# A change to a kernel

A Trainium2 kernel in Tile. Each change is traced through the code before it is run; then its result is given, and at the end why.

## The inputs

The reference program's inputs, by name, type and shape:

~~~text
L0_attn_x: float32 [2, 2048, 256]
L0_attn_Wq: float32 [256, 128]
L0_attn_Wk: float32 [256, 128]
L0_attn_Wv: float32 [256, 128]
L0_attn_Wo: float32 [128, 256]
L0_ffn_v_first: float32 [4, 512, 256]
L0_ffn_capital_shares: float32 [3]
L0_ffn_ln1_w: float32 [256]
L0_ffn_ln1_b: float32 [256]
L0_ffn_ln2_w: float32 [256]
L0_ffn_ln2_b: float32 [256]
L0_ffn_Wr: float32 [256, 256]
L0_ffn_Wv: float32 [256, 256]
L0_ffn_Wo: float32 [256, 256]
L0_ffn_Ws: float32 [256, 256]
L0_ffn_K_rwkv: float32 [2, 256, 1024]
L0_ffn_V_rwkv: float32 [2, 1024, 256]
L0_ffn_conf_rwkv: float32 [2, 256]
L0_ffn_W1: float32 [256, 256]
L0_ffn_W2: float32 [256, 256]
L0_ffn_W3: float32 [256, 256]
L0_ffn_conf_trans: float32 [256]
L0_ffn_w_diff: float32 [256]
L0_ffn_W_aff: float32 [256, 3]
L0_ffn_W_bridge: float32 [256, 256]
~~~

## The kernel

This version passes the check below. Parts that the changes do not touch are left out, as marked.

~~~python
from contextlib import ExitStack
import concourse.bass as bass
import concourse.tile as tile
from concourse import mybir
from concourse.masks import make_causal_mask, make_identity
from concourse._compat import with_exitstack
F32 = mybir.dt.float32
I32 = mybir.dt.int32
AF = mybir.ActivationFunctionType
ALU = mybir.AluOpType
AX = mybir.AxisListType
PSUM = bass.MemoryType.PSUM
DRAM = bass.MemoryType.DRAM
P = 128
C = 256
KC = C // P
H = 1024
HC = H // P
E = 3
DK = 128
TB = 4
TG = TB * P
RT = 2 * E + 1
RC = 32
RG = 8
YN, HN, XR, ID, WT, RW = 0, C, 2 * C, 3 * C, 3 * C + 1, 3 * C + 2
EPS = 1e-5
CONF_EPS = 1e-6
MASK = -1e30
# ... lines 30 to 37 stand in the diff
def run(steps):
    for _ in steps:
        pass
def chain(*parts):
    for steps in parts:
        yield from steps
def advance(steps, n):
    for _ in range(n):
        next(steps, None)
def interleave(main, side, every, steps=1):
    for n, _ in enumerate(main):
        if n % every == every - 1:
            advance(side, steps)
    run(side)
@with_exitstack
def kernel_body(ctx: ExitStack, tc: tile.TileContext, a: dict, out: bass.AP):
    nc = tc.nc
    x_in = a["x"].flatten_outer_dims()
    out = out.flatten_outer_dims()
    B, T, _ = a["x"].shape
    NT = x_in.shape[0]
# ... lines 59 to 69 stand in the diff
    wpool = ctx.enter_context(tc.tile_pool(name="weights", bufs=1))
    small = ctx.enter_context(tc.tile_pool(name="small", bufs=4))
    sort_pool = ctx.enter_context(tc.tile_pool(name="sort", bufs=2))
    p_mm = ctx.enter_context(tc.tile_pool(name="p_mm", bufs=6, space=PSUM))
    p_tp = ctx.enter_context(tc.tile_pool(name="p_tp", bufs=2, space=PSUM))
    dram = ctx.enter_context(tc.tile_pool(name="dram", bufs=1, space=DRAM))
    ident = const.tile([P, P], F32, name="ident")
    make_identity(nc, ident)
    causal = const.tile([P, P], F32, name="causal")
    make_causal_mask(nc, causal, mask_val=MASK)
    mhalf = const.tile([P, 2, TB], F32, name="mhalf")
    nc.gpsimd.memset(mhalf, -0.5)
    ones = const.tile([P, P], F32, name="ones")
    nc.gpsimd.memset(ones, 1.0)
    before = const.tile([P, P], F32, name="before")
# ... lines 85 to 115 stand in the diff
                ins,
                w.name,
# ... lines 118 to 127 stand in the diff
    w_v = load(wpool, "w_v", a["Wv"], KC, C, nc.scalar)
    nc.scalar.dma_start(lnp, a["ln_params"])
    w_o = load(wpool, "w_o", a["Wo"], KC, C, nc.scalar)
    w_s2 = wpool.tile([P, KC, C], F32, name="w_s2", tag="w_s2")
    later = {}
    def load_later():
        nc.sync.dma_start(shares, a["shares"])
        for name, key in (("w_1", "W1"), ("w_3", "W3")):
            later[name] = load(wpool, name, a[key], KC, C, nc.sync)
        for name in ("q", "k", "v"):
            later[f"wa_{name}"] = load(wpool, f"wa_{name}", a[f"attn_W{name}"], KC, DK, nc.sync)
        later["wa_o"] = wpool.tile([P, C], F32, name="wa_o", tag="wa_o")
        nc.sync.dma_start(later["wa_o"], a["attn_Wo"])
# ... lines 141 to 152 left out
        ps = p_tp.tile([P, 2, KC], F32, name="ps_b", tag="tp")
# ... lines 154 to 185 left out
        ps = p_tp.tile([P, KC, RT], F32, name="ps_rg", tag="tp")
# ... lines 187 to 235 left out
    def apply_norm(dst, src, mv, r, on_dve):
        shift = small.tile([P, TB], F32, name="shift")
# ... lines 238 to 252 left out
    def normalize(dst, src):
        mv = moments(src)
        ve = plus_eps(mv)
        apply_norm(dst, src, mv, inverse_root(ve, root_guess(ve, 1), 1)[:, 0, :], TB // 2)
    def transposed(src, c):
        ps = p_tp.tile([P, TG], F32, name="ps_t", tag="tp")
        for t in range(TB):
            nc.tensor.transpose(ps[:, t * P : (t + 1) * P], src[:, t, c * P : (c + 1) * P], ident)
        return ps
    def affine(dst, ps, ln, c):
        j = 2 * KC * ln + c
# ... lines 264 to 266 left out
    def project(w, m, src_t):
        ps = p_mm.tile([P, TG], F32, name="ps_p", tag="mm")
        for k in range(KC):
            nc.tensor.matmul(
                ps, lhsT=w[:, k, m * P : (m + 1) * P], rhs=src_t[:, k, :], start=k == 0, stop=k == KC - 1
# ... lines 272 to 278 stand in the diff
        def start(self):
            seg, n = self.seg, self.n
            self.x = seg["x"][n]
            self.mv = moments(self.x)
            self.ve = plus_eps(self.mv)
            nc.vector.tensor_scalar(
                self.ve[:, 1, :], self.mv[:, :, 1], 1.0 + EPS, EPS * EPS, ALU.mult, ALU.add
            )
            self.r0 = root_guess(self.ve, 2)
        def norm1(self, on_dve):
            seg, n = self.seg, self.n
            if n == len(seg["rows"]):
                seg["rows"].append(self.work.tile([P, TB, RW], F32, name="rows", bufs=seg["bufs"]))
            self.rows = seg["rows"][n]
            self.yn, self.hn, self.x_r = (self.rows[:, :, c : c + C] for c in (YN, HN, XR))
# ... lines 294 to 304 left out
        def r(self, m):
            ps_r = project(w_r, m, self.y_t)
            self.sig[m] = self.work.tile([P, TG], F32, name="sig", bufs=2)
# ... lines 308 to 318 left out
        def mix(self):
            for t0 in range(0, TB, 2):
# ... lines 321 to 331 left out
                for i in range(2):
                    t = t0 + i
                    nc.vector.scalar_tensor_tensor(
# ... lines 335 to 338 left out
                        ALU.mult,
                        ALU.add,
                    )
        def route(self, part):
            if part == 0:
                self.ps_c = p_tp.tile([P, P], F32, name="ps_rc", tag="tp")
            w, src = ((route_y, self.y_t), (route_g, self.gate_t))[part]
            for k in range(KC):
                for t in range(TB):
                    nc.tensor.matmul(
                        self.ps_c[t * RC : (t + 1) * RC, :],
                        lhsT=w[:, k, :],
                        rhs=src[:, k, t * P : (t + 1) * P],
                        start=part == 0 and k == 0,
                        stop=part == 1 and k == KC - 1,
# ... lines 354 to 363 stand in the diff
            self.ve = plus_eps(self.mv)
            self.r0 = root_guess(self.ve, 1)
            nc.vector.scalar_tensor_tensor(self.x_r, self.hn, 0.5, self.x, ALU.mult, ALU.add)
        def norm2(self):
            self.r2 = inverse_root(self.ve, self.r0, 1)[:, 0, :]
            apply_norm(self.hn, self.hn, self.mv, self.r2, 0)
        def logits(self):
            ps = p_tp.tile([P, TB, RC], F32, name="ps_route", tag="tp")
            nc.tensor.transpose(ps.rearrange("p t r -> p (t r)"), self.by_col, ident)
            logits = sort_pool.tile([P, TB, RT], F32, name="logits")
            nc.vector.tensor_mul(logits, ps[:, :, 0:RT], self.back.unsqueeze(2).to_broadcast([P, TB, RT]))
            nc.vector.tensor_add(logits, logits, ps[:, :, RG : RG + RT])
            nc.vector.tensor_mul(logits, logits, self.r2.unsqueeze(2).to_broadcast([P, TB, RT]))
            nc.vector.tensor_add(logits, logits, route_b.unsqueeze(1).to_broadcast([P, TB, RT]))
            self.by_kind = logits.rearrange("p t c -> p c t")
            self.conf = sort_pool.tile([P, E + 1, TB], F32, name="sig4")
            if self.by_exp:
                nc.scalar.activation(self.conf, self.by_kind[:, 0 : E + 1, :], AF.Exp, scale=-1.0)
                nc.vector.tensor_scalar_add(self.conf, self.conf, 1.0)
                nc.vector.reciprocal(self.conf, self.conf)
            else:
# ... lines 385 to 390 stand in the diff
            nc.vector.tensor_mul(bids, bids, self.conf[:, E : E + 1, :].to_broadcast([P, E, TB]))
            nc.vector.tensor_add(bids, bids, self.by_kind[:, E + 1 :, :])
            most = sort_pool.tile([P, 2, TB], F32, name="most")
            nc.vector.tensor_max(most, bids[:, 0:2, :], bids[:, 1:3, :])
            wins = self.wins = sort_pool.tile([P, E, TB], F32, name="wins")
            nc.vector.tensor_tensor(wins[:, 0, :], bids[:, 0, :], most[:, 1, :], ALU.is_ge)
            nc.vector.tensor_tensor(wins[:, 2, :], bids[:, 2, :], most[:, 0, :], ALU.is_gt)
            nc.vector.scalar_tensor_tensor(
                wins[:, 1, :], wins[:, 0, :], 1.0, wins[:, 2, :], ALU.is_lt, ALU.subtract
            )
            for t in range(TB):
                at = self.n * TB + t
                nc.vector.tensor_add(upto[:, :, at + 1], upto[:, :, at], wins[:, :, t])
        def rank(self):
            at = self.n * TB
# ... lines 406 to 410 left out
        def slot(self):
            won = sort_pool.tile([P, E, TB], F32, name="won")
            nc.vector.tensor_mul(won, self.conf[:, 0:E, :], self.wins)
            weight = sort_pool.tile([P, 2, TB], F32, name="weight")
            nc.vector.reduce_sum(weight[:, 0, :], won.rearrange("p e t -> p t e"), axis=AX.X)
            nc.vector.tensor_scalar_add(weight[:, 1, :], weight[:, 0, :], CONF_EPS)
            nc.vector.reciprocal(weight[:, 1, :], weight[:, 1, :])
            nc.vector.scalar_tensor_tensor(
                self.rows[:, :, WT], weight[:, 0, :], 0.5, weight[:, 1, :], ALU.mult, ALU.mult
            )
            slot = sort_pool.tile([P, E, TB], F32, name="slot")
            nc.vector.tensor_add(slot, self.ps_rank, first)
            nc.vector.tensor_mul(slot, slot, self.wins)
            self.slots = sort_pool.tile([P, TB], I32, name="slots")
            nc.vector.tensor_add(slot[:, 0, :], slot[:, 0, :], slot[:, 1, :])
            nc.vector.tensor_add(self.slots, slot[:, 0, :], slot[:, 2, :])
        def move(self):
            for t in range(TB):
# ... lines 429 to 435 stand in the diff
                    ).ins,
                )
    def moved(seg, ins):
# ... lines 439 to 495 stand in the diff
            return todo[i] if 0 <= i < len(todo) else None
        def move(group):
            group.move()
            on_move()
        todo[0].start()
        todo[0].norm1(TB // 2)
        yield
        todo[1].start()
        todo[0].columns()
        yield
        for m in range(KC):
            todo[0].r(m)
            yield
            todo[0].v(m)
            yield
        todo[1].norm1(0)
        for i, this in enumerate(todo):
            late, following, further = at(i - 1), at(i + 1), at(i + 2)
            if late and late.n == GB - 1:
                late = None
# ... lines 516 to 542 left out
            if following:
                following.r(1)
                yield
            if this.n == GB - 1:
                this.rank()
                this.slot()
                yield
                move(this)
                finish(this.seg)
                yield
            if further:
                further.start()
            if following:
                following.v(1)
                yield
# ... lines 558 to 583 stand in the diff
                        lhsT=w[:, k, (m0 + j) * P : (m0 + j + 1) * P],
                        rhs=cols[:, k, :],
                        start=k == 0,
# ... lines 587 to 595 stand in the diff
                        lhsT=src[:, j, i * P : (i + 1) * P],
                        rhs=w[:, j, :],
                        start=j == 0,
# ... lines 599 to 606 stand in the diff
                    rows[:, i, WT : WT + 1],
                    rows[:, i, XR : XR + C],
                    ALU.mult,
# ... lines 610 to 651 stand in the diff
                self.cols = columns(self.rows, HN, 1)
# ... lines 653 to 674 stand in the diff
            yield
            todo[1].load_rows()
            todo[0].columns()
            yield
            for i, block in enumerate(todo):
                if i + 1 < len(todo):
                    todo[i + 1].load_weights()
                if i + 2 < len(todo):
                    todo[i + 2].load_rows()
                yield from block.first()
                if i + 1 < len(todo):
                    todo[i + 1].columns()
                    yield
                yield from block.second()
        def in_turn(todo):
            for block in todo:
                block.load_rows()
                block.load_weights()
# ... lines 693 to 707 stand in the diff
        stat = work
        def qkv(made):
            q_t = work.tile([P, T], F32, name="q_t")
            k_t = work.tile([P, T], F32, name="k_t")
            v = work.tile([P, T // P, DK], F32, name="v")
            made.update(q_t=q_t, k_t=k_t, v=v)
            for n in range(GB):
                if n < len(normed):
                    xn = normed[n]
                else:
                    xn = work.tile([P, TB, C], F32, name="xn", bufs=2)
# ... lines 719 to 723 left out
                cols = slice(n * TG, (n + 1) * TG)
# ... lines 725 to 738 left out
        def scores(n, seq, probs):
            for i in range(TB):
# ... lines 741 to 758 left out
                shift = stat.tile([P, 1], F32, name="shift", bufs=6)
# ... lines 760 to 777 left out
        def values(n, seq, probs):
            ps_o = p_mm.tile([P, TG], F32, name="ps_o", tag="mm")
            blocks = (n + 1) * TB
            def keys_first(j):
                i0 = max(0, j - n * TB)
                ps = p_tp.tile([P, TG], F32, name="ps_pt", tag="tp")
                for i in range(i0, TB):
                    nc.tensor.transpose(
                        ps[:, i * P : (i + 1) * P], probs[i][0][:, j * P : (j + 1) * P], ident
                    )
                p_tr = work.tile([P, TG], F32, name="p_tr", bufs=3)
                if j % 2:
                    nc.scalar.copy(p_tr[:, i0 * P :], ps[:, i0 * P :])
                else:
                    nc.vector.tensor_copy(p_tr[:, i0 * P :], ps[:, i0 * P :])
                return p_tr, i0
            ahead = keys_first(0)
            for j in range(blocks):
                (p_tr, i0), ahead = ahead, keys_first(j + 1) if j + 1 < blocks else None
                nc.tensor.matmul(
                    ps_o[:, i0 * P :],
                    lhsT=seq["v"][:, j, :],
                    rhs=p_tr[:, i0 * P :],
                    start=j == 0,
                    stop=j == blocks - 1,
                )
                yield
            o_t = work.tile([P, TG], F32, name="o_t")
            nc.scalar.copy(o_t, ps_o)
            yield
            for t0 in range(0, TB, 2):
                ps = p_tp.tile([P, 2, C], F32, name="ps_out", tag="tp")
                for i in range(2):
                    t = t0 + i
                    nc.tensor.matmul(
                        ps[:, i, :], lhsT=o_t[:, t * P : (t + 1) * P], rhs=later["wa_o"], start=True, stop=True
                    )
                for i in range(2):
                    t = t0 + i
                    nc.vector.scalar_tensor_tensor(
                        x[n][:, t, :], ps[:, i, :], probs[t][1], x[n][:, t, :], ALU.mult, ALU.add
                    )
            yield
        seq, probs = {}, []
        yield from qkv(seq)
        yield from scores(0, seq, probs)
        for n in range(GB):
            following = []
            side = scores(n + 1, seq, following) if n + 1 < GB else iter(())
            for i, _ in enumerate(values(n, seq, probs)):
                if i % (n + 1) == n:
                    next(side, None)
                yield
            yield from side
            probs = following
    def pool(name, side):
        return tc.tile_pool(name=name, bufs=1, side=side, reuse_waits="tile")
    def until_placed(steps, seg):
# ... lines 836 to 842 stand in the diff
                return token_tiles(x_in, b * GB + n)
            for n in range(GB):
                fetch(front_pool, s0, n, x_of(0, n), GB + 2)
                if n == 1:
                    load_later()
            run(prepare(expert_pool))
            folding = fold_state(expert_pool)
# ... lines 850 to 859 stand in the diff
                if waiting:
                    n = waiting.pop(0)
                    fetch(front_pool, s1, n, x_of(1, n), GB + 2)
            following = front(front_pool, [s0, s1], on_move=next_x)
            with tc.manual_schedule(engines={nc.tensor.engine, nc.vector.engine, nc.scalar.engine}):
                run(until_placed(following, s0))
                run(folding)
                advance(following, AHEAD)
            def normed():
                for n in range(GB):
                    normalize(t0["rows"][n][:, :, YN : YN + C], t0["x"][n])
# ... lines 871 to 888 stand in the diff
            next(main)
        interleave(main, ahead(), 4)
# ... lines 891 to 908 stand in the diff
    import concourse.bacc as bacc
    from concourse.bass_utils import run_bass_kernel_spmd
    f = {n.removeprefix("L0_ffn_"): np.asarray(v) for n, v in inputs.items()}
    ln = np.stack([f["ln1_w"], f["ln1_b"], f["ln2_w"], f["ln2_b"]])
    given = {
        "x": f["L0_attn_x"],
        "ln_params": ln.reshape(4, KC, P).transpose(2, 0, 1).reshape(P, 4 * KC),
        "shares": np.broadcast_to(f["capital_shares"][None, :, None], (P, E, TB)),
        "route": np.concatenate(
            [
                f["conf_rwkv"].T,
# ... lines 920 to 923 left out
            axis=1,
# ... lines 925 to 943 left out
~~~

## The check

Each version is built for the chip and then run in the instruction-level simulator with its race detector on. The run must end, and the outputs must be finite and agree with the reference within bounds. A version can fail by a data race, a semaphore race, a deadlock, NaN or inf, wrong values, a read of memory that it has not written, or a refusal by the build. The simulator fills memory that was never written with NaN and refuses most reads of bytes that still belong to an earlier tile. Tile gives a tile its slot at its first write; tiles of one tag take their slots in the order in which the code first writes them, while other ready work may be reordered; a deadlock over slots is found when the kernel is built.

## Change 1, to the kernel above

~~~diff
--- before.py
+++ after.py
@@ -30,8 +30,8 @@
 ATTN_SCALE = DK ** -0.5
 BLK = 256
 NI = BLK // P
-RW_DONE = 6
-GT_DONE = 3
+RW_WHOLE, RW_REST = 4, 6
+GT_WHOLE, GT_REST = 2, 4
 AHEAD = 10
 def accumulate(*sizes):
     return [sum(sizes[: i + 1]) for i in range(len(sizes))]
@@ -59,11 +59,10 @@
     NG = NT // TG
     GB = T // TG
     ST = T // P
-    RW_MAX = T // BLK + 1
-    GT_MAX = T // BLK
-    REGION = T + BLK
-    BLANK = E * REGION
-    SLOTS = BLANK + BLK
+    SQ = E - 1
+    POS = NT // BLK + SQ
+    REGION = BLK + NT
+    SLOTS = E * REGION
     def token_tiles(t, g):
         return t[g * TG : (g + 1) * TG, :].rearrange("(t p) d -> p t d", p=P)
     const = ctx.enter_context(tc.tile_pool(name="const", bufs=1))
@@ -85,31 +84,40 @@
     nc.gpsimd.affine_select(
         before, ones, pattern=[[1, P]], compare_op=ALU.is_gt, fill=0.0, base=0, channel_multiplier=-1
     )
-    count = const.tile([P, RW_MAX], F32, name="count")
-    starts = const.tile([P, RW_MAX], F32, name="starts")
-    for n in range(RW_MAX):
+    count = const.tile([P, POS], F32, name="count")
+    starts = const.tile([P, POS], F32, name="starts")
+    for n in range(POS):
         nc.gpsimd.memset(count[:, n : n + 1], float(n))
         nc.gpsimd.memset(starts[:, n : n + 1], float(n * BLK))
+    spare = const.tile([P, E], F32, name="spare")
+    nc.gpsimd.memset(spare, float(P))
+    nc.gpsimd.memset(spare[:, SQ:], 0.0)
     ids = const.tile([P, B, ST], I32, name="ids")
     for b in range(B):
         nc.gpsimd.iota(ids[:, b, :], pattern=[[P, ST]], base=b * T, channel_multiplier=1)
+    row_of = const.tile([P, NI], F32, name="row_of")
+    nc.vector.tensor_copy(row_of, ids[:, 0, 0:NI])
     first = const.tile([P, E, TB], F32, name="first")
     for e in range(E):
-        nc.gpsimd.memset(first[:, e, :], float(e * REGION))
+        nc.gpsimd.memset(first[:, e, :], float(e * REGION + BLK))
     blank = const.tile([P, RW], F32, name="blank")
     nc.gpsimd.memset(blank, 0.0)
-    nc.gpsimd.memset(blank[:, ID : ID + 1].bitcast(I32), NT)
+    nc.gpsimd.memset(blank[:, ID : ID + 1], float(NT))
     lnp = const.tile([P, 4 * KC], F32, name="lnp")
     shares = const.tile([P, E, TB], F32, name="shares")
     def load(pool, name, ap, k, n, eng):
         t = pool.tile([P, k, n], F32, name=name, tag=name)
         eng.dma_start(t, ap.rearrange("(k p) n -> p k n", p=P))
         return t
-    def fetch(work, seg, n, src, bufs, after=()):
+    def fetch(work, seg, n, src, bufs, after=(), beside=None):
         rows = work.tile([P, TB, RW], F32, name="rows", bufs=bufs)
         seg["rows"].append(rows)
         seg["x"].append(rows[:, :, XR : XR + C])
-        wait_for(nc.sync.dma_start(seg["x"][n], src).ins, after)
+        ins = nc.sync.dma_start(seg["x"][n], src).ins
+        if beside is not None:
+            tc.declare_no_dep(ins, group=beside, reason="what may still come there has it fetched again")
+            tc.add_to_no_dep_group(beside, ins)
+        wait_for(ins, after)
     def wait_for(ins, writes):
         for w in writes:
             tc.add_manual_dep(
@@ -118,10 +126,10 @@
                 mybir.DependencyInfo(mybir.DependencyClass.Sync, mybir.DependencyReason.DATA),
                 reason="any of these may write what is read",
             )
-    by_slot = [dram.tile([SLOTS, RW], F32, name=f"by_slot{b}", tag=f"by_slot{b}") for b in range(B)]
-    x_mid = [dram.tile([T, C], F32, name=f"x_mid{b}", tag=f"x_mid{b}") for b in range(B)]
-    def slot_rows(b, slot, c=0):
-        return by_slot[b][bass.ds(slot, BLK), c:].rearrange("(i p) d -> p i d", p=P)
+    by_slot = dram.tile([SLOTS, RW], F32, name="by_slot", tag="by_slot")
+    x_mid = dram.tile([NT, C], F32, name="x_mid", tag="x_mid")
+    def slot_rows(slot, n, c=0):
+        return by_slot[bass.ds(slot, n * P), c:].rearrange("(i p) d -> p i d", p=P)
     def blank_rows(c=0):
         return blank[:, c:].unsqueeze(1).to_broadcast([P, NI, RW - c])
     w_r = load(wpool, "w_r", a["Wr"], KC, C, nc.scalar)
@@ -272,7 +280,7 @@
             )
         return ps
     groups = []
-    RW_AT, GT_AT, FILL_AT, MORE_AT, STEER = accumulate(RW_MAX, RW_MAX, GT_MAX, E, 1)
+    RW_AT, GT_AT, HALF_AT, MORE_AT, STEER = accumulate(POS, POS, POS, SQ, 1)
     class Group:
         def __init__(self, work, seg, n, by_exp):
             self.work, self.seg, self.n, self.by_exp = work, seg, n, by_exp
@@ -354,10 +362,10 @@
                     )
             if part == 0:
                 return
-            self.by_col = self.work.tile([P, P], F32, name="by_col", bufs=2)
+            self.by_col = self.work.tile([P, P], F32, name="by_col")
             nc.scalar.copy(self.by_col, self.ps_c)
             nc.scalar.copy(
-                self.rows[:, :, ID].bitcast(I32), self.seg["ids"][:, self.n * TB : (self.n + 1) * TB]
+                self.rows[:, :, ID], self.seg["ids"][:, self.n * TB : (self.n + 1) * TB]
             )
         def deviation(self):
             self.mv = moments(self.hn)
@@ -385,6 +393,8 @@
                 nc.scalar.activation(self.conf, self.by_kind[:, 0 : E + 1, :], AF.Sigmoid)
         def choose(self):
             upto = self.seg["upto"]
+            if self.n == 0 and self.seg["prior"] is not None:
+                nc.vector.tensor_copy(upto[:, :, 0], self.seg["prior"]["upto"][:, :, ST])
             conf = self.conf[:, 0:E, :]
             bids = sort_pool.tile([P, E, TB], F32, name="bids")
             nc.vector.tensor_mul(bids, conf, shares)
@@ -429,7 +439,7 @@
                 moved(
                     self.seg,
                     nc.gpsimd.indirect_dma_start(
-                        out=by_slot[self.seg["b"]],
+                        out=by_slot,
                         out_offset=bass.IndirectOffsetOnAxis(ap=self.slots[:, t : t + 1], axis=0),
                         in_=self.rows[:, t, :],
                         in_offset=None,
@@ -439,57 +449,134 @@
         tc.declare_no_dep(ins, group=seg["moves"], reason="each row has one writer")
         tc.add_to_no_dep_group(seg["moves"], ins)
         seg["moved"].append(ins)
-    def segment(b, numbers, bufs):
+    def segment(b, bufs, prior=None, waited=False):
         upto = sort_pool.tile([P, E, ST + 1], F32, name="upto")
-        nc.vector.memset(upto[:, :, 0], 0.0)
+        if prior is None:
+            nc.vector.memset(upto[:, :, 0], 0.0)
         groups.append(f"moves{b}_{len(groups)}")
         return {
-            "b": b, "ids": numbers, "bufs": bufs, "rows": [], "x": [], "upto": upto, "moved": [],
-            "moves": groups[-1],
+            "b": b, "ids": ids[:, b, :], "bufs": bufs, "rows": [], "x": [], "upto": upto, "moved": [],
+            "moves": groups[-1], "prior": prior, "waited": waited,
         }
     def finish(seg):
-        upto, b = seg["upto"], seg["b"]
         ps = p_tp.tile([P, E], F32, name="ps_n", tag="tp")
-        nc.tensor.matmul(ps, lhsT=ones, rhs=upto[:, :, ST], start=True, stop=True)
+        nc.tensor.matmul(ps, lhsT=ones, rhs=seg["upto"][:, :, ST], start=True, stop=True)
         n_of = sort_pool.tile([P, E], F32, name="n_of")
         nc.vector.tensor_copy(n_of, ps)
-        n0, n1, n2 = (n_of[:, e : e + 1] for e in range(E))
         steer = sort_pool.tile([P, STEER], I32, name="steer")
-        idle = sort_pool.tile([P, RW_MAX], F32, name="idle")
-        nc.vector.tensor_scalar(idle[:, 0:GT_MAX], starts[:, 0:GT_MAX], n2, float(BLANK), ALU.is_ge, ALU.mult)
+        seg["skip"] = sort_pool.tile([P, STEER], F32, name="skip", bufs=1) if seg["prior"] is not None else None
+        (finish_whole if seg["prior"] is None else finish_rest)(seg, n_of, steer)
+        seg["steer"], seg["n_of"] = steer, n_of
+    def blocks_below(limits):
+        below = sort_pool.tile([P, E, POS], F32, name="below", bufs=1)
+        for e in range(E):
+            nc.vector.tensor_scalar(below[:, e, :], starts, limits[:, e : e + 1], None, ALU.is_lt)
+        number = sort_pool.tile([P, E], F32, name="number", bufs=1)
+        nc.vector.reduce_sum(number, below, axis=AX.X)
+        return number, below
+    def finish_whole(seg, n_of, steer):
+        limits = sort_pool.tile([P, E], F32, name="limits", bufs=1)
+        nc.vector.tensor_scalar_add(limits, n_of, float(1 - BLK))
+        whole, _ = blocks_below(limits)
+        valid = sort_pool.tile([P, POS], F32, name="valid", bufs=1)
+        n = GT_WHOLE
+        nc.vector.tensor_scalar(valid[:, 0:n], count[:, 0:n], whole[:, SQ : SQ + 1], None, ALU.is_lt)
         nc.vector.scalar_tensor_tensor(
-            steer[:, GT_AT : GT_AT + GT_MAX],
-            starts[:, 0:GT_MAX],
-            float(2 * REGION),
-            idle[:, 0:GT_MAX],
-            ALU.add,
-            ALU.max,
+            steer[:, GT_AT : GT_AT + n], starts[:, 0:n], float(SQ * REGION + BLK), valid[:, 0:n], ALU.add, ALU.mult
         )
-        nc.vector.tensor_add(steer[:, FILL_AT : FILL_AT + E], n_of, first[:, :, 0])
-        below = sort_pool.tile([P, 2, RW_MAX], F32, name="below")
-        nc.vector.tensor_scalar(below[:, 0, :], starts, n0, None, ALU.is_lt)
-        nc.vector.tensor_scalar(below[:, 1, :], starts, n1, None, ALU.is_lt)
-        ends = sort_pool.tile([P, 4], F32, name="ends")
-        nc.vector.reduce_sum(ends[:, 0:2], below, axis=AX.X)
-        nc.vector.tensor_add(ends[:, 1:2], ends[:, 0:1], ends[:, 1:2])
-        nc.vector.tensor_scalar(ends[:, 2:3], ends[:, 0:1], -float(BLK), float(REGION), ALU.mult, ALU.add)
-        second = sort_pool.tile([P, RW_MAX], F32, name="second")
-        nc.vector.tensor_scalar(second, count, ends[:, 0:1], None, ALU.is_ge)
-        nc.vector.tensor_copy(steer[:, 0:RW_MAX], second)
-        nc.vector.scalar_tensor_tensor(second, second, ends[:, 2:3], starts, ALU.mult, ALU.add)
-        nc.vector.tensor_scalar(idle, count, ends[:, 1:2], float(BLANK), ALU.is_ge, ALU.mult)
-        nc.vector.tensor_max(steer[:, RW_AT : RW_AT + RW_MAX], second, idle)
-        more = sort_pool.tile([P, 2], F32, name="more")
-        nc.vector.tensor_scalar(more[:, 0:1], ends[:, 1:2], float(RW_DONE), None, ALU.is_gt)
-        nc.vector.tensor_scalar(more[:, 1:2], n2, float(GT_DONE * BLK), None, ALU.is_gt)
-        nc.vector.tensor_max(steer[:, MORE_AT : MORE_AT + 1], more[:, 0:1], more[:, 1:2])
-        for e in range(E):
-            end = nc.sync.value_load(
-                steer[0:1, FILL_AT + e : FILL_AT + e + 1], min_val=e * REGION, max_val=e * REGION + T
-            )
-            c = YN if e == 2 else HN
-            moved(seg, nc.sync.dma_start(slot_rows(b, end, c), blank_rows(c)).ins)
-        seg["steer"] = steer
+        n = RW_WHOLE
+        shift = sort_pool.tile([P, 2], F32, name="shift_b", bufs=1)
+        nc.vector.tensor_scalar(shift[:, 0:1], whole[:, 0:1], -float(BLK), float(REGION), ALU.mult, ALU.add)
+        nc.vector.tensor_add(shift[:, 1:2], whole[:, 0:1], whole[:, 1:2])
+        second = sort_pool.tile([P, POS], F32, name="second", bufs=1)
+        nc.vector.tensor_scalar(second[:, 0:n], count[:, 0:n], whole[:, 0:1], None, ALU.is_ge)
+        nc.vector.tensor_copy(steer[:, 0:n], second[:, 0:n])
+        nc.vector.tensor_scalar(valid[:, 0:n], count[:, 0:n], shift[:, 1:2], None, ALU.is_lt)
+        nc.vector.scalar_tensor_tensor(
+            second[:, 0:n], second[:, 0:n], shift[:, 0:1], starts[:, 0:n], ALU.mult, ALU.add
+        )
+        nc.vector.scalar_tensor_tensor(
+            steer[:, RW_AT : RW_AT + n], second[:, 0:n], float(BLK), valid[:, 0:n], ALU.add, ALU.mult
+        )
+        done = seg["done"] = sort_pool.tile([P, E], F32, name="done")
+        nc.vector.tensor_scalar_min(done[:, 0:1], whole[:, 0:1], float(RW_WHOLE))
+        nc.vector.tensor_scalar(done[:, 1:2], done[:, 0:1], -1.0, float(RW_WHOLE), ALU.mult, ALU.add)
+        nc.vector.tensor_tensor(done[:, 1:2], done[:, 1:2], whole[:, 1:2], ALU.min)
+        nc.vector.tensor_scalar_min(done[:, 2:3], whole[:, 2:3], float(GT_WHOLE))
+    def finish_rest(seg, n_of, steer):
+        done, n_first = seg["prior"]["done"], seg["prior"]["n_of"]
+        base = first[:, 0:SQ, 0]
+        limits = sort_pool.tile([P, E], F32, name="limits", bufs=1)
+        nc.vector.tensor_sub(limits, n_of, spare)
+        number, room = blocks_below(limits)
+        left = sort_pool.tile([P, E], F32, name="left", bufs=1)
+        nc.vector.tensor_sub(left, number, done)
+        last = sort_pool.tile([P, E], F32, name="last", bufs=1)
+        nc.vector.tensor_scalar_add(last, n_of, -float(BLK))
+        valid = sort_pool.tile([P, POS], F32, name="valid", bufs=1)
+        second = sort_pool.tile([P, POS], F32, name="second", bufs=1)
+        at = sort_pool.tile([P, 6], F32, name="at", bufs=1)
+        skip = seg["skip"]
+        nc.vector.tensor_scalar_mul(at[:, 0:1], done[:, 2:3], float(BLK))
+        nc.vector.tensor_sub(at[:, 5:6], at[:, 0:1], last[:, 2:3])
+        nc.vector.tensor_scalar_add(skip[:, GT_AT : GT_AT + POS], starts, at[:, 5:6])
+        nc.vector.tensor_scalar(second, starts, at[:, 0:1], last[:, 2:3], ALU.add, ALU.min)
+        nc.vector.tensor_scalar(valid, count, left[:, 2:3], None, ALU.is_lt)
+        nc.vector.scalar_tensor_tensor(
+            steer[:, GT_AT : GT_AT + POS], second, float(SQ * REGION + BLK), valid, ALU.add, ALU.mult
+        )
+        more = sort_pool.tile([P, SQ], F32, name="more", bufs=1)
+        nc.vector.tensor_scalar(more, left[:, 0:SQ], -1.0, 0.0, ALU.add, ALU.max)
+        has = sort_pool.tile([P, E], F32, name="has", bufs=1)
+        nc.vector.tensor_sub(has[:, 0:SQ], left[:, 0:SQ], more)
+        nc.gpsimd.memset(has[:, SQ:], 1.0)
+        one = sort_pool.tile([P, SQ], F32, name="one", bufs=1)
+        nc.vector.scalar_tensor_tensor(one, done[:, 0:SQ], float(BLK), last[:, 0:SQ], ALU.mult, ALU.min)
+        nc.vector.scalar_tensor_tensor(
+            skip[:, RW_AT : RW_AT + SQ], done[:, 0:SQ], float(BLK), last[:, 0:SQ], ALU.mult, ALU.subtract
+        )
+        nc.vector.tensor_add(one, one, base)
+        nc.vector.tensor_mul(steer[:, RW_AT : RW_AT + SQ], one, has[:, 0:SQ])
+        nc.vector.tensor_copy(steer[:, 0:SQ], count[:, 0:SQ])
+        n = POS - SQ
+        second, valid = second[:, 0:n], valid[:, 0:n]
+        place, end = room[:, 0, 0:n], room[:, 1, 0:n]
+        nc.vector.tensor_scalar(second, count[:, 0:n], more[:, 0:1], None, ALU.is_ge)
+        nc.vector.tensor_copy(steer[:, SQ : SQ + n], second)
+        nc.vector.tensor_sub(at[:, 1:2], last[:, 1:2], last[:, 0:1])
+        nc.vector.tensor_scalar(end, second, at[:, 1:2], last[:, 0:1], ALU.mult, ALU.add)
+        nc.vector.tensor_sub(at[:, 2:3], done[:, 1:2], done[:, 0:1])
+        nc.vector.tensor_scalar(at[:, 2:3], at[:, 2:3], more[:, 0:1], float(BLK), ALU.subtract, ALU.mult)
+        nc.vector.tensor_scalar(at[:, 3:4], done[:, 0:1], float(BLK), float(BLK), ALU.mult, ALU.add)
+        nc.vector.scalar_tensor_tensor(place, second, at[:, 2:3], starts[:, 0:n], ALU.mult, ALU.add)
+        nc.vector.scalar_tensor_tensor(
+            skip[:, RW_AT + SQ : RW_AT + POS], place, at[:, 3:4], end, ALU.add, ALU.subtract
+        )
+        nc.vector.scalar_tensor_tensor(place, place, at[:, 3:4], end, ALU.add, ALU.min)
+        nc.vector.scalar_tensor_tensor(place, second, float(REGION), place, ALU.mult, ALU.add)
+        nc.vector.tensor_add(at[:, 4:5], more[:, 0:1], more[:, 1:2])
+        nc.vector.tensor_scalar(valid, count[:, 0:n], at[:, 4:5], None, ALU.is_lt)
+        nc.vector.scalar_tensor_tensor(
+            steer[:, RW_AT + SQ : RW_AT + POS], place, float(BLK), valid, ALU.add, ALU.mult
+        )
+        half = sort_pool.tile([P, 2, SQ], F32, name="half", bufs=1)
+        nc.vector.scalar_tensor_tensor(half[:, 0, :], number[:, 0:SQ], float(BLK), limits[:, 0:SQ], ALU.mult, ALU.min)
+        nc.vector.scalar_tensor_tensor(
+            skip[:, HALF_AT : HALF_AT + SQ], number[:, 0:SQ], float(BLK), limits[:, 0:SQ], ALU.mult, ALU.subtract
+        )
+        nc.vector.tensor_add(half[:, 0, :], half[:, 0, :], base)
+        nc.vector.scalar_tensor_tensor(half[:, 1, :], number[:, 0:SQ], float(BLK), n_of[:, 0:SQ], ALU.mult, ALU.is_lt)
+        nc.vector.tensor_mul(steer[:, HALF_AT : HALF_AT + SQ], half[:, 0, :], half[:, 1, :])
+        flags = sort_pool.tile([P, E + 2], F32, name="flags", bufs=1)
+        if seg["waited"]:
+            nc.vector.tensor_add(has, has, done)
+            nc.vector.scalar_tensor_tensor(flags[:, 0:E], has, float(BLK), n_first, ALU.mult, ALU.is_lt)
+        else:
+            nc.vector.memset(flags[:, 0:E], 0.0)
+        nc.vector.tensor_scalar(flags[:, E : E + 1], at[:, 4:5], float(RW_REST - SQ), None, ALU.is_gt)
+        nc.vector.tensor_scalar(flags[:, E + 1 : E + 2], left[:, 2:3], float(GT_REST), None, ALU.is_gt)
+        nc.vector.reduce_max(at[:, 5:6], flags, axis=AX.X)
+        nc.vector.tensor_copy(steer[:, MORE_AT : MORE_AT + 1], at[:, 5:6])
     def front(work, segs, by_exp=0, on_move=lambda: None):
         todo = [Group(work, seg, n, b * GB + n < by_exp) for b, seg in enumerate(segs) for n in range(GB)]
         def at(i):
@@ -558,26 +645,31 @@
             if further:
                 further.norm1(0)
                 yield
-    def experts(work, segs, dests, redo=None):
-        for b, seg in enumerate(segs):
-            seg["results"], seg["moves_out"] = [], f"results{b}_{len(groups)}"
-            groups.append(seg["moves_out"])
+    def experts(work, segs, dest, redo=None):
+        sent = {n: {"name": f"results{n}_{len(groups)}", "all": []} for n in ("first", "rest")}
+        for one in sent.values():
+            groups.append(one["name"])
+        soon, late = sent["first"], sent["rest"]
+        for seg, n in zip(segs, sent):
+            seg["results"], seg["moves_out"] = sent[n]["all"], sent[n]["name"]
         def columns(rows, at, ln):
-            ps = p_tp.tile([P, KC, BLK], F32, name="ps_bt", tag="tp")
+            ni = rows.shape[1]
+            ps = p_tp.tile([P, KC, BLK], F32, name="ps_bt", tag="tp")[:, :, 0 : ni * P]
             for c in range(KC):
-                for i in range(NI):
+                for i in range(ni):
                     nc.tensor.transpose(
                         ps[:, c, i * P : (i + 1) * P],
                         rows[:, i, at + c * P : at + (c + 1) * P],
                         ident,
                     )
-            cols = work.tile([P, KC, BLK], F32, name=f"cols{ln}", bufs=2)
+            cols = work.tile([P, KC, BLK], F32, name=f"cols{ln}", bufs=2)[:, :, 0 : ni * P]
             for c in range(KC):
                 affine(cols[:, c, :], ps[:, c, :], ln, c)
             return cols
-        def pair(w, m0, cols):
-            ps = p_mm.tile([P, 2, BLK], F32, name="ps_b", tag="mm")
-            for j in range(2):
+        def several(w, m0, cols):
+            n = cols.shape[2]
+            ps = p_mm.tile([P, 2 * BLK // n, n], F32, name="ps_b", tag="mm")
+            for j in range(2 * BLK // n):
                 for k in range(KC):
                     nc.tensor.matmul(
                         ps[:, j, :],
@@ -587,9 +679,10 @@
                         stop=k == KC - 1,
                     )
             return ps
-        def back_to_rows(b, src, w, n, rows, branch):
+        def back_to_rows(src, w, n, rows, skip, group):
+            ni = rows.shape[1]
             acc = p_mm.tile([P, NI, C], F32, name="acc", tag="mm")
-            for i in range(NI):
+            for i in range(ni):
                 for j in range(n):
                     nc.tensor.matmul(
                         acc[:, i, :],
@@ -599,8 +692,19 @@
                         stop=j == n - 1,
                     )
                 yield
+            where = work.tile([P, NI], I32, name="where", bufs=2)
+            if skip is None:
+                nc.vector.tensor_copy(where[:, 0:ni], rows[:, :, ID])
+            else:
+                other = work.tile([P, NI], F32, name="other", bufs=2)
+                nc.vector.tensor_scalar(other[:, 0:ni], row_of[:, 0:ni], skip, float(NT), ALU.is_lt, ALU.mult)
+                if group is late and redo is not None:
+                    early = work.tile([P, NI], F32, name="early", bufs=2)
+                    nc.vector.tensor_scalar(early[:, 0:ni], rows[:, :, ID], float(T), float(NT), ALU.is_lt, ALU.mult)
+                    nc.vector.tensor_add(other[:, 0:ni], other[:, 0:ni], early[:, 0:ni])
+                nc.vector.tensor_add(where[:, 0:ni], other[:, 0:ni], rows[:, :, ID])
             res = work.tile([P, NI, C], F32, name="res", bufs=2)
-            for i in range(NI):
+            for i in range(ni):
                 nc.vector.scalar_tensor_tensor(
                     res[:, i, :],
                     acc[:, i, :],
@@ -610,42 +714,56 @@
                     ALU.add,
                 )
                 ins = nc.gpsimd.indirect_dma_start(
-                    out=dests[b],
-                    out_offset=bass.IndirectOffsetOnAxis(ap=rows[:, i, ID : ID + 1].bitcast(I32), axis=0),
+                    out=dest,
+                    out_offset=bass.IndirectOffsetOnAxis(ap=where[:, i : i + 1], axis=0),
                     in_=res[:, i, :],
                     in_offset=None,
-                    bounds_check=dests[b].shape[0] - 1,
+                    bounds_check=NT - 1,
                     oob_is_err=False,
                 ).ins
-                if not branch:
-                    moves = segs[b]["moves_out"]
-                    tc.declare_no_dep(ins, group=moves, reason="each token has a row of its own")
-                    tc.add_to_no_dep_group(moves, ins)
-                    segs[b]["results"].append(ins)
-            yield
-        def load_rows(b, at, c):
-            rows = work.tile([P, NI, RW], F32, name="rows_in", bufs=3)
-            slot = nc.sync.value_load(segs[b]["steer"][0:1, at : at + 1], min_val=0, max_val=BLANK)
-            wait_for(nc.sync.dma_start(rows[:, :, c:], slot_rows(b, slot, c)).ins, segs[b]["moved"])
+                if group is not None:
+                    for one in sent.values():
+                        if one is group or one is soon:
+                            tc.declare_no_dep(
+                                ins, group=one["name"], reason="each token has a row of its own"
+                            )
+                    tc.add_to_no_dep_group(group["name"], ins)
+                    group["all"].append(ins)
+            yield
+        def load_rows(b, at, n, c):
+            rows = work.tile([P, NI, RW], F32, name="rows_in", bufs=3)[:, 0:n, :]
+            slot = nc.sync.value_load(segs[b]["steer"][0:1, at : at + 1], min_val=0, max_val=SLOTS - BLK)
+            ins = nc.sync.dma_start(rows[:, :, c:], slot_rows(slot, n, c)).ins
+            if b == 0:
+                moves = segs[1]["moves"]
+                tc.declare_no_dep(ins, group=moves, reason="rows of the other segment's tokens")
+                tc.add_to_no_dep_group(moves, ins)
+            for seg in segs[: b + 1]:
+                wait_for(ins, seg["moved"])
             return rows
-        def rw_weights(b, n):
-            e = nc.sync.value_load(segs[b]["steer"][0:1, n : n + 1], min_val=0, max_val=1)
+        def rw_weights(e):
             w_k = work.tile([P, KC, H], F32, name="w_k", bufs=2)
             nc.sync.dma_start(w_k, a["K_rwkv"][bass.ds(e, 1)].rearrange("e (k p) n -> p (e k) n", p=P))
             w_e = work.tile([P, HC, C], F32, name="w_e", bufs=2)
             nc.sync.dma_start(w_e, a["V_rwkv"][bass.ds(e, 1)].rearrange("e (k p) n -> p (e k) n", p=P))
             return w_k, w_e
         class Block:
-            def __init__(self, b, kind, n, branch=False):
-                self.b, self.kind, self.n, self.branch = b, kind, n, branch
+            def __init__(self, b, kind, n, group=None):
+                self.b, self.kind, self.n, self.group = b, kind, n, group
             def load_rows(self):
-                if self.kind == "gt":
-                    self.rows = load_rows(self.b, GT_AT + self.n, YN)
-                else:
-                    self.rows = load_rows(self.b, RW_AT + self.n, HN)
+                at, n, c = {
+                    "gt": (GT_AT, NI, YN), "rw": (RW_AT, NI, HN), "half": (HALF_AT, 1, HN)
+                }[self.kind]
+                self.at = at
+                self.rows = load_rows(self.b, at + self.n, n, c)
             def load_weights(self):
                 if self.kind == "rw":
-                    self.w = rw_weights(self.b, self.n)
+                    e = nc.sync.value_load(
+                        segs[self.b]["steer"][0:1, self.n : self.n + 1], min_val=0, max_val=SQ - 1
+                    )
+                    self.w = rw_weights(e)
+                elif self.kind == "half":
+                    self.w = rw_weights(self.n)
             def columns(self):
                 if self.kind == "gt":
                     self.cols_y = columns(self.rows, YN, 0)
@@ -653,22 +771,26 @@
             def first(self):
                 if self.kind == "gt":
                     sig = work.tile([P, 2, BLK], F32, name="gt_sig", bufs=1)
-                    nc.scalar.activation(sig, pair(w_s2, 0, self.cols_y), AF.Sigmoid)
+                    nc.scalar.activation(sig, several(w_s2, 0, self.cols_y), AF.Sigmoid)
                     yield
                     self.mid = work.tile([P, KC, BLK], F32, name="gated", bufs=2)
-                    nc.vector.tensor_mul(self.mid, pair(later["w_1"], 0, self.cols), sig)
+                    nc.vector.tensor_mul(self.mid, several(later["w_1"], 0, self.cols), sig)
                     yield
                     return
-                self.mid = work.tile([P, HC, BLK], F32, name="hid", bufs=2)
-                for j in range(0, HC, 2):
-                    ps = pair(self.w[0], j, self.cols)
-                    relu = work.tile([P, 2, BLK], F32, name="relu", bufs=2)
+                n = self.cols.shape[2]
+                self.mid = work.tile([P, HC, BLK], F32, name="hid", bufs=2)[:, :, 0:n]
+                step = 2 * BLK // n
+                for j in range(0, HC, step):
+                    ps = several(self.w[0], j, self.cols)
+                    relu = work.tile([P, 2 * BLK], F32, name="relu", bufs=2).rearrange("p (j n) -> p j n", n=n)
                     nc.scalar.activation(relu, ps, AF.Relu)
-                    nc.vector.tensor_mul(self.mid[:, j : j + 2, :], ps, relu)
+                    nc.vector.tensor_mul(self.mid[:, j : j + step, :], ps, relu)
                     yield
             def second(self):
                 w, n = (later["w_3"], KC) if self.kind == "gt" else (self.w[1], HC)
-                yield from back_to_rows(self.b, self.mid, w, n, self.rows, self.branch)
+                skip = segs[self.b]["skip"]
+                skip = None if skip is None else skip[:, self.at + self.n : self.at + self.n + 1]
+                yield from back_to_rows(self.mid, w, n, self.rows, skip, self.group)
         def pipelined(todo):
             todo[0].load_rows()
             todo[0].load_weights()
@@ -693,15 +815,20 @@
                 block.columns()
                 yield from block.first()
                 yield from block.second()
-        todo = [("gt", n) for n in range(GT_DONE)] + [("rw", n) for n in range(RW_DONE)]
-        yield from pipelined([Block(b, *x) for b in range(B) for x in todo])
-        flags = [seg["steer"][0:1, MORE_AT : MORE_AT + 1] for seg in segs]
-        any_more = sort_pool.tile([P, 1], I32, name="any_more")
-        nc.vector.tensor_max(any_more[0:1, :], *flags)
-        more = nc.values_load(any_more[0:1, :], min_val=0, max_val=1)
-        todo = [("gt", n) for n in range(GT_DONE, GT_MAX)] + [("rw", n) for n in range(RW_DONE, RW_MAX)]
+        todo = [Block(0, "gt", n, soon) for n in range(GT_WHOLE)]
+        todo += [Block(0, "rw", n, soon) for n in range(RW_WHOLE)]
+        todo += [Block(1, "gt", 0, soon)] + [Block(1, "rw", n, soon) for n in range(SQ)]
+        todo += [Block(1, "gt", n, late) for n in range(1, GT_REST)]
+        todo += [Block(1, "rw", n, late) for n in range(SQ, RW_REST)]
+        todo += [Block(1, "half", n, late) for n in reversed(range(SQ))]
+        yield from pipelined(todo)
+        more = nc.values_load(segs[1]["steer"][0:1, MORE_AT : MORE_AT + 1], min_val=0, max_val=1)
         with tc.If(more > 0, preferred_fallthrough_block=False):
-            run(in_turn([Block(b, *x, branch=True) for b in range(B) for x in todo]))
+            again = redo is not None
+            todo = [("gt", n) for n in range(1 if again else GT_REST, NT // BLK)]
+            todo += [("rw", n) for n in range(SQ if again else RW_REST, POS)]
+            todo += [("half", n) for n in range(SQ) if again]
+            run(in_turn([Block(1, *x) for x in todo]))
             if redo is not None:
                 run(redo())
     def attention(work, x, normed=()):
@@ -836,7 +963,8 @@
         while "steer" not in seg:
             next(steps)
             yield
-    s0, s1 = (segment(b, ids[:, 0, :], GB + 2) for b in range(B))
+    s0 = segment(0, GB + 2)
+    s1 = segment(1, GB + 2, s0, waited=True)
     with pool("experts0", "right") as expert_pool:
         with pool("front0", "left") as front_pool:
             def x_of(b, n):
@@ -850,10 +978,10 @@
             advance(folding, 1)
             for n in range(2):
                 fetch(front_pool, s1, n, x_of(1, n), GB + 2)
-            for b in range(B):
-                nc.sync.dma_start(slot_rows(b, BLANK), blank_rows())
+            for e in range(E):
+                nc.sync.dma_start(slot_rows(e * REGION, NI), blank_rows())
             nc.sync.dma_start(
-                x_mid[0].rearrange("(t p) d -> p t d", p=P), blank[:, 0:C].unsqueeze(1).to_broadcast([P, ST, C])
+                x_mid[0:T, :].rearrange("(t p) d -> p t d", p=P), blank[:, 0:C].unsqueeze(1).to_broadcast([P, ST, C])
             )
             waiting = list(range(2, GB))
             def next_x():
@@ -871,18 +999,19 @@
                     yield
             def again():
                 for n in range(GB):
-                    nc.sync.dma_start(t0["x"][n], token_tiles(x_mid[0], n))
+                    wait_for(nc.sync.dma_start(t0["x"][n], token_tiles(x_mid, n)).ins, s0["results"] + s1["results"])
                 yield from normed()
             main = experts(expert_pool, [s0, s1], x_mid, again)
             following = until_placed(following, s1)
             for _ in following:
                 next(main)
-                next(following, None)
+                advance(following, 2)
         front_pool = ctx.enter_context(pool("front1", "left"))
-        t0, t1 = (segment(b, ids[:, b, :], GB) for b in range(B))
+        t0 = segment(0, GB)
+        t1 = segment(1, GB, t0)
         def ahead():
             for n in range(GB):
-                fetch(front_pool, t0, n, token_tiles(x_mid[0], n), GB, s0["results"])
+                fetch(front_pool, t0, n, token_tiles(x_mid, n), GB, s0["results"], s1["moves_out"])
                 yield
             yield from normed()
         while len(s1["results"]) == 0:
@@ -891,18 +1020,18 @@
     with pool("attention", "right") as work:
         for n in range(GB):
             x = front_pool.tile([P, TB, C], F32, name=f"x{n}")
-            wait_for(nc.sync.dma_start(x, token_tiles(x_mid[1], n)).ins, s1["results"])
+            wait_for(nc.sync.dma_start(x, token_tiles(x_mid, GB + n)).ins, s0["results"] + s1["results"])
             t1["x"].append(x)
         run(attention(work, t0["x"], [r[:, :, YN : YN + C] for r in t0["rows"]]))
         following = front(front_pool, [t0, t1], by_exp=GB + 1)
         interleave(attention(work, t1["x"]), until_placed(following, t0), 1)
         advance(following, AHEAD)
     expert_pool = ctx.enter_context(pool("experts1", "right"))
-    main = experts(expert_pool, [t0, t1], [out, out])
+    main = experts(expert_pool, [t0, t1], out)
     following = until_placed(following, t1)
     for _ in following:
         next(main)
-        next(following, None)
+        advance(following, 2)
     run(main)
 def kernel(**inputs):
     import numpy as np
~~~

### Trace

1. The diff, in order.
   - Constants: `RW_WHOLE, RW_REST = 4, 6`, `GT_WHOLE, GT_REST = 2, 4`. Layout: `POS`, `REGION = BLK + NT`, `SLOTS = E * REGION`.
   - New const tiles `spare`, `row_of`; `first` starts at `e*REGION+BLK`; `blank` holds ID as the float NT.
   - `fetch` gains `beside`. `by_slot` and `x_mid` become single DRAM tiles.
   - `steer` has new offsets. `by_col` drops to one buffer. The ID becomes fp32.
   - `choose` copies the prior `upto`; `segment` takes `prior` and `waited`.
   - `finish` splits into `finish_whole` and `finish_rest`; end-of-region blank fills go.
   - `experts` has groups `soon` and `late`, variable block widths, `where`/`other`/`early`, and "half" blocks.
   - The driver: static blank writes, new waits, `advance(following, 2)`.

2. Sizes. The constants fit T = 2048, B = 2: NT = 4096, GB = 4, POS = 18, REGION = 4352, SLOTS = 13056. `accumulate(POS, POS, POS, SQ, 1)` gives 18, 36, 54, 56, 57. `steer` and `skip` are 57 wide and each slice stays inside. The highest load start is 2*4352 + 256 + (4096-256) = 12800 = `SLOTS - BLK`, which matches `max_val`.

3. `finish_whole`, example counts 700, 700, 648. `limits` = n-255; starts below 445 are 0 and 256, so `whole` = 2, 2, and for gt 393 also gives 2. rw position 2: `second` = 1, start 512 + (4352-512) + 256 = 4608 = `first[1]`. `done` = 2, min(4-2, 2) = 2, 2. Only full blocks are read, all written by segment 0's moves. An invalid position gives 0, whose 256 rows are blank.

4. Do b=0 loads touch anything never written? `steer[:, 0:4]`, `RW_AT..+4` and `GT_AT..+2` are exactly what `Block(0, ...)` reads. `MORE_AT` is read only from `segs[1]`. Closed.

5. `finish_rest`, totals 1400, 1400, 1296. `limits` = 1272, 1272, 1296; `number` = 5, 5, 6; `left` = 3, 3, 4; `more` = 2, 2. For the tail at c = 2, expert 1: 512 + (2-2-2)*256 + 768 = 768 = (done+1)*256, as it must be. c = 3 gives 1024, below `last` = 1144. The half starts at min(1280, 1272) = 1272 and `skip` = 8, so rows 0..7 belong to an earlier block. Flags: 4 > 4 is false, 4 > 4 is false.

6. Small counts. With n = 100, the half has `limits` = -28 and start base-28, inside the 256 blank rows; `skip` = 28. Blank rows hold ID 4096, which exceeds `bounds_check=NT - 1`. A gt block at n < 256 likewise begins in blanks. The removed end fills have no remaining use, since `min` with `last` never reads past n.

7. Two writers of one token? `other` = NT where `row_of < skip`, and `row_of` = p + 128i matches the `(i p)` order. Clamped blocks therefore drop the rows of earlier blocks. In fp32 all indices up to 12288 are exact, and the `I32` output `where` is written over the `0:ni` columns that are read.

8. The fetch of t0 beside `late` writes. It waits on `s0["results"]`, the `soon` list. The loop `while len(s1["results"]) == 0` runs until a late result exists, so that list is complete. Late blocks with `redo` set add NT where ID < T, so no late write lands in rows 0..T-1. Were those tokens written by `soon`? Flag `(has+done)*BLK < n_first`: (1+2)*256 = 768 ≥ 700. If it were false coverage, the branch repeats blocks with unmasked IDs and `again` refetches. The rows are prefilled by `x_mid[0:T, :]`, so no NaN is read early.

9. b=0 loads against segment 1 moves in the shared `by_slot`. The load is declared in `segs[1]["moves"]`, and ranks of segment 1 continue from the copied `upto[:, :, ST]`, so those moves land past every full block of segment 0. `wait_for(ins, seg["moved"])` covers segment 0's moves; b=1 loads wait for both. The blank writes precede segment 0's moves in the code.

10. Does Python reach `segs[1]["steer"]` too early? Block 6 is loaded at i = 4, after 2 + 2*6 + 2*8 = 30 main steps. `following` advances three steps each, 90 in all, for four groups less `AHEAD`. Lines 516 to 542 are left out, so the yield count per group is not exact; about 15 each would leave roughly 50. The margin is ample.

11. Slots. `upto` has two buffers: s0, s1, t0, t1 in first-write order. The copy from s0's `upto` is in s1's first `choose`, before t0's memset. `done` and `n_of` have two, and s1 reads s0's before t0 writes. `skip` has one; t1 writes it after the first `experts` is finished. `room` reuses rows of `below` only after `reduce_sum`.

12. `by_col` with one buffer: the writer is `route(1)`, the reader `logits`. If a following `route(1)` preceded this `logits` under the manual order, there might be a deadlock. The order stands in the left-out lines 516 to 542, so nothing printed shows it.

13. The half block. `several` with n = 128 makes [P, 4, 128], 2048 bytes, one bank; accumulation groups run one after another, each first matmul carrying the start flag, which the Trainium skill's PSUM page allows, as no two groups are open at once. `step` = 4, j = 0 and 4 cover HC = 8. `relu` is rearranged to [P, 4, 128]. Transposes and `affine` take 128 columns. `acc` uses i = 0 only.

14. Operands. The pointer scalars are fp32 [P,1]; `gpsimd.memset(has...)` touches SBUF only. `later`, `row_of` and `spare` are written before use. Pool growth is about 1 to 2 KiB of small tiles, partly repaid by `by_col`; the total cannot be formed.

15. In the branch, writes have no group and follow normal tracking, though they may repeat late rows. Balanced counts leave the flag 0, so this weighs little.

16. Weighing. No certain fault appears in the printed lines. The remaining risks are the left-out order around `by_col`, and the t0 fetch beside `late` writes, the riskiest new access, which closes with `float(T), float(NT), ALU.is_lt, ALU.mult` and the wait on `s0["results"]`. The forecast is a pass.

Verdict before the run: it passes the check (chance of passing: 73 in 100).

### Result

The version passed the check. It also gave the right result on a Trainium2 chip.

## Why change 1 passed

A near version failed with a data race:

~~~text
RaceCondition: Single-core race (core 0)
WRITE(x_mid_145) without proper synchronization with prior op WRITE(x_mid_145) that updates DMASW5_49 to 112, but this WRITE only waited on DMASW5_49 >= 96. Both are SDMA packets (numbered per (queue, engine) ring, over the whole run, in the order their producers registered them): prior is packet #53 on SWDGE queue 0 (qPoolDynamic) engine 7; current is packet #54 on SWDGE queue 0 (qPoolDynamic) engine 0: different SDMA engines of one queue, and nothing but a waited semaphore orders packets across engines. Remedy: wait the earlier DMA's semaphore before issuing the later one, or keep every pack [cut]
[cut]
~~~

From that version to this one (the hunks that bear on the fault; 8 others are left out):

~~~diff
--- before.py
+++ after.py
@@ -96,4 +96,6 @@
     for b in range(B):
         nc.gpsimd.iota(ids[:, b, :], pattern=[[P, ST]], base=b * T, channel_multiplier=1)
+    row_of = const.tile([P, NI], F32, name="row_of")
+    nc.vector.tensor_copy(row_of, ids[:, 0, 0:NI])
     first = const.tile([P, E, TB], F32, name="first")
     for e in range(E):
@@ -361,8 +363,8 @@
             if part == 0:
                 return
-            self.by_col = self.work.tile([P, P], F32, name="by_col", bufs=2)
+            self.by_col = self.work.tile([P, P], F32, name="by_col")
             nc.scalar.copy(self.by_col, self.ps_c)
             nc.scalar.copy(
-                self.rows[:, :, ID].bitcast(I32), self.seg["ids"][:, self.n * TB : (self.n + 1) * TB]
+                self.rows[:, :, ID], self.seg["ids"][:, self.n * TB : (self.n + 1) * TB]
             )
         def deviation(self):
@@ -463,4 +465,5 @@
         nc.vector.tensor_copy(n_of, ps)
         steer = sort_pool.tile([P, STEER], I32, name="steer")
+        seg["skip"] = sort_pool.tile([P, STEER], F32, name="skip", bufs=1) if seg["prior"] is not None else None
         (finish_whole if seg["prior"] is None else finish_rest)(seg, n_of, steer)
         seg["steer"], seg["n_of"] = steer, n_of
@@ -514,5 +517,8 @@
         second = sort_pool.tile([P, POS], F32, name="second", bufs=1)
         at = sort_pool.tile([P, 6], F32, name="at", bufs=1)
+        skip = seg["skip"]
         nc.vector.tensor_scalar_mul(at[:, 0:1], done[:, 2:3], float(BLK))
+        nc.vector.tensor_sub(at[:, 5:6], at[:, 0:1], last[:, 2:3])
+        nc.vector.tensor_scalar_add(skip[:, GT_AT : GT_AT + POS], starts, at[:, 5:6])
         nc.vector.tensor_scalar(second, starts, at[:, 0:1], last[:, 2:3], ALU.add, ALU.min)
         nc.vector.tensor_scalar(valid, count, left[:, 2:3], None, ALU.is_lt)
@@ -524,7 +530,10 @@
         has = sort_pool.tile([P, E], F32, name="has", bufs=1)
         nc.vector.tensor_sub(has[:, 0:SQ], left[:, 0:SQ], more)
-        nc.vector.memset(has[:, SQ:], 1.0)
+        nc.gpsimd.memset(has[:, SQ:], 1.0)
         one = sort_pool.tile([P, SQ], F32, name="one", bufs=1)
         nc.vector.scalar_tensor_tensor(one, done[:, 0:SQ], float(BLK), last[:, 0:SQ], ALU.mult, ALU.min)
+        nc.vector.scalar_tensor_tensor(
+            skip[:, RW_AT : RW_AT + SQ], done[:, 0:SQ], float(BLK), last[:, 0:SQ], ALU.mult, ALU.subtract
+        )
         nc.vector.tensor_add(one, one, base)
         nc.vector.tensor_mul(steer[:, RW_AT : RW_AT + SQ], one, has[:, 0:SQ])
@@ -541,4 +550,7 @@
         nc.vector.tensor_scalar(at[:, 3:4], done[:, 0:1], float(BLK), float(BLK), ALU.mult, ALU.add)
         nc.vector.scalar_tensor_tensor(place, second, at[:, 2:3], starts[:, 0:n], ALU.mult, ALU.add)
+        nc.vector.scalar_tensor_tensor(
+            skip[:, RW_AT + SQ : RW_AT + POS], place, at[:, 3:4], end, ALU.add, ALU.subtract
+        )
         nc.vector.scalar_tensor_tensor(place, place, at[:, 3:4], end, ALU.add, ALU.min)
         nc.vector.scalar_tensor_tensor(place, second, float(REGION), place, ALU.mult, ALU.add)
@@ -550,10 +562,16 @@
         half = sort_pool.tile([P, 2, SQ], F32, name="half", bufs=1)
         nc.vector.scalar_tensor_tensor(half[:, 0, :], number[:, 0:SQ], float(BLK), limits[:, 0:SQ], ALU.mult, ALU.min)
+        nc.vector.scalar_tensor_tensor(
+            skip[:, HALF_AT : HALF_AT + SQ], number[:, 0:SQ], float(BLK), limits[:, 0:SQ], ALU.mult, ALU.subtract
+        )
         nc.vector.tensor_add(half[:, 0, :], half[:, 0, :], base)
         nc.vector.scalar_tensor_tensor(half[:, 1, :], number[:, 0:SQ], float(BLK), n_of[:, 0:SQ], ALU.mult, ALU.is_lt)
         nc.vector.tensor_mul(steer[:, HALF_AT : HALF_AT + SQ], half[:, 0, :], half[:, 1, :])
         flags = sort_pool.tile([P, E + 2], F32, name="flags", bufs=1)
-        nc.vector.tensor_add(has, has, done)
-        nc.vector.scalar_tensor_tensor(flags[:, 0:E], has, float(BLK), n_first, ALU.mult, ALU.is_lt)
+        if seg["waited"]:
+            nc.vector.tensor_add(has, has, done)
+            nc.vector.scalar_tensor_tensor(flags[:, 0:E], has, float(BLK), n_first, ALU.mult, ALU.is_lt)
+        else:
+            nc.vector.memset(flags[:, 0:E], 0.0)
         nc.vector.tensor_scalar(flags[:, E : E + 1], at[:, 4:5], float(RW_REST - SQ), None, ALU.is_gt)
         nc.vector.tensor_scalar(flags[:, E + 1 : E + 2], left[:, 2:3], float(GT_REST), None, ALU.is_gt)
@@ -661,5 +680,5 @@
                     )
             return ps
-        def back_to_rows(src, w, n, rows, group):
+        def back_to_rows(src, w, n, rows, skip, group):
             ni = rows.shape[1]
             acc = p_mm.tile([P, NI, C], F32, name="acc", tag="mm")
@@ -674,4 +693,15 @@
                     )
                 yield
+            where = work.tile([P, NI], I32, name="where", bufs=2)
+            if skip is None:
+                nc.vector.tensor_copy(where[:, 0:ni], rows[:, :, ID])
+            else:
+                other = work.tile([P, NI], F32, name="other", bufs=2)
+                nc.vector.tensor_scalar(other[:, 0:ni], row_of[:, 0:ni], skip, float(NT), ALU.is_lt, ALU.mult)
+                if group is late and redo is not None:
+                    early = work.tile([P, NI], F32, name="early", bufs=2)
+                    nc.vector.tensor_scalar(early[:, 0:ni], rows[:, :, ID], float(T), float(NT), ALU.is_lt, ALU.mult)
+                    nc.vector.tensor_add(other[:, 0:ni], other[:, 0:ni], early[:, 0:ni])
+                nc.vector.tensor_add(where[:, 0:ni], other[:, 0:ni], rows[:, :, ID])
             res = work.tile([P, NI, C], F32, name="res", bufs=2)
             for i in range(ni):
@@ -686,5 +716,5 @@
                 ins = nc.gpsimd.indirect_dma_start(
                     out=dest,
-                    out_offset=bass.IndirectOffsetOnAxis(ap=rows[:, i, ID : ID + 1].bitcast(I32), axis=0),
+                    out_offset=bass.IndirectOffsetOnAxis(ap=where[:, i : i + 1], axis=0),
                     in_=res[:, i, :],
                     in_offset=None,
@@ -694,7 +724,7 @@
                 if group is not None:
                     for one in sent.values():
-                        if one is group or one is sent["first"]:
+                        if one is group or one is soon:
                             tc.declare_no_dep(
-                                ins, group=one["name"], reason="what is written twice is written with the same values"
+                                ins, group=one["name"], reason="each token has a row of its own"
                             )
                     tc.add_to_no_dep_group(group["name"], ins)
@@ -725,4 +755,5 @@
                     "gt": (GT_AT, NI, YN), "rw": (RW_AT, NI, HN), "half": (HALF_AT, 1, HN)
                 }[self.kind]
+                self.at = at
                 self.rows = load_rows(self.b, at + self.n, n, c)
             def load_weights(self):
@@ -758,5 +789,7 @@
             def second(self):
                 w, n = (later["w_3"], KC) if self.kind == "gt" else (self.w[1], HC)
-                yield from back_to_rows(self.mid, w, n, self.rows, self.group)
+                skip = segs[self.b]["skip"]
+                skip = None if skip is None else skip[:, self.at + self.n : self.at + self.n + 1]
+                yield from back_to_rows(self.mid, w, n, self.rows, skip, self.group)
         def pipelined(todo):
             todo[0].load_rows()
~~~

The easiest place to break is the scatter into `x_mid`. Blocks clamped back by `ALU.min`, such as the one starting at `last`, hold rows that an earlier block also holds, while `tc.declare_no_dep` removes the order between their writes.

The new lines give each token one writer. `skip` records how far a block was pulled back. `nc.vector.tensor_scalar(other[:, 0:ni], row_of[:, 0:ni], skip, float(NT), ALU.is_lt, ALU.mult)` then adds NT to the index of each repeated row, and `bounds_check=NT - 1` with `oob_is_err=False` drops it.

The near version scattered straight from `rows[:, i, ID : ID + 1]`, under the reason `"what is written twice is written with the same values"`. Its run reported two `x_mid` writes on qPoolDynamic, engines 7 and 0, the later waiting for 96 where 112 was needed. The message does not name the blocks; likely they were a clamped block and its predecessor. Equal values excuse nothing: by the message, and by the Trainium skill's DMA page, only a waited semaphore orders two DMAs across engines. In the hunks shown, this version removes the overlap and adds no wait, so `"each token has a row of its own"` becomes true. The chip run gave the right result.

The trace in hindsight. Step 7 decided it: "Clamped blocks therefore drop the rows of earlier blocks". The numbers of steps 2, 3, 5, 6, 10 and 13 recount correctly: 12800, 4608, 768, a skip of 8, a skip of 28, 30 main steps and a 2048-byte bank. Step 2's T = 2048 is in the printed shape of `L0_attn_x`; B = 2 stands there too and follows from the removed line that unpacks `range(B)` into `s0, s1`. Step 10's "about 15 each" and step 12 rested on left-out lines; the pass settles that `steer` was there in time and that one `by_col` buffer builds. Step 16 ranked the t0 fetch as riskiest, whereas the near run broke on the repeated writes that step 7 closes. Whether the run took the `tc.If` branch is not shown.

To carry over. When indirect writes are declared free of dependencies and block starts are clamped, check that every destination row has at most one in-bounds writer over all the groups declared free of each other. Writing the same value twice is still a race.
